# A change to a kernel

A Trainium2 kernel in raw Bass. Each change is traced through the code before it is run; then its result is given, and at the end why.

## The inputs

From the reference program:

~~~python
kernel_name = 'mk_vit_tower_d1_tok_img768_r4_48a25b'
~~~

The reference program's inputs, by name, type and shape:

~~~text
x: float32 [64, 3, 96, 96]
L0_tok_conv_w: float32 [192, 3, 16, 16]
L0_tok_conv_b: float32 [192]
L0_tok_pos_table: float32 [1024, 192]
L0_attn_Wq: float32 [192, 192]
L0_attn_Wk: float32 [192, 192]
L0_attn_bk: float32 [192]
L0_attn_Wv: float32 [192, 192]
L0_attn_bv: float32 [192]
L0_attn_gq: float32 [192]
L0_attn_gk: float32 [192]
L0_attn_Wo: float32 [192, 192]
L0_attn_bo: float32 [192]
L0_ffn_Ws: float32 [192, 9]
L0_ffn_bs: float32 [9]
L0_ffn_W1: float32 [9, 192, 768]
L0_ffn_b1: float32 [9, 768]
L0_ffn_W2: float32 [9, 768, 192]
L0_ffn_b2: float32 [9, 192]
~~~

## The kernel

This version passes the check below. Parts that the changes do not touch are left out, as marked.

~~~python
from contextlib import ExitStack
import concourse.bass as bass
from concourse import mybir
F32 = mybir.dt.float32
I32 = mybir.dt.int32
ALU = mybir.AluOpType
ACT = mybir.ActivationFunctionType
AX = mybir.AxisListType
P = 128
IMAGES, CHANNELS, SIDE = 64, 3, 96
PATCH = 16
GRID = SIDE // PATCH
SEQ = GRID * GRID
TOKENS = IMAGES * SEQ
TILES = TOKENS // P
D = 192
DB = D - P
# ... lines 18 to 25 stand in the diff
EXPERTS = 9
EPS = 1e-5
GROUPS = (TOKENS + (EXPERTS - 1) * (P - 1)) // P
AHEAD = 10
EARLY_ROWS = 4
ROW = D + 2
STEP_IMAGES = 2
ROW_PARTS = ((0, 2), (2, 8), (8, TILES))
STEPS = IMAGES // STEP_IMAGES
BASES_FIRST = 12
PAIR_STEPS = STEPS // 2
SPREAD_LAG, SCORE_LAG, WEIGH_LAG = 6, 7, 8
# ... lines 38 to 57 stand in the diff
    with ExitStack() as ctx:
        def sb(name, cols, dt=F32):
# ... lines 60 to 66 stand in the diff
        B2 = sb("B2", EXPERTS * D)
        H = sb("H", TILES * D)
        QK = sb("QK", 4 * TOKENS)
        CST = sb("CST", NCONST)
        WO = sb("WO", 2 * D)
        WR = sb("WR", 2 * EXPERTS)
# ... lines 73 to 77 left out
        IDS = sb("IDS", TILES, I32)
# ... lines 79 to 81 left out
        def const(name, rows=P):
            a, b = CONSTS[name]
            return CST[0:rows, a:b]
        ARENA = sb("ARENA", 5800)
        marks = [0]
        def cut(n):
            a = marks[0]
            marks[0] += n
            assert marks[0] <= 5800
            return ARENA[:, a:a + n]
        PT = [cut(KC * P) for _ in range(2)]
# ... lines 93 to 99 stand in the diff
        XR = [cut(D) for _ in range(2)]
        at = marks[0]
        XF = [cut(ROW) for _ in range(2)]
# ... lines 103 to 105 left out
        OR = [cut(2 * P) for _ in range(2)]
        BASE = [cut(D) for _ in range(4)]
        RT = cut(8 * TE)
# ... lines 109 to 115 stand in the diff
        W1R = ring(0, 2 * DFF)
# ... lines 117 to 130 stand in the diff
        MVQK = [sb(f"MVQK{i}", 4) for i in range(2)]
        RSH = [sb(f"RSH{i}", 1) for i in range(2)]
        RSQK = [sb(f"RSQK{i}", 2) for i in range(2)]
# ... lines 134 to 138 left out
        QA, QB = QK[:, 0:TOKENS], QK[:, TOKENS:2 * TOKENS]
        KA, KB = QK[:, 2 * TOKENS:3 * TOKENS], QK[:, 3 * TOKENS:4 * TOKENS]
# ... lines 141 to 150 left out
        gains_in = sem("gains_in")
        conv_w_in = sem("conv_w_in")
        qkv_w_in = sem("qkv_w_in")
        mixer_w_in = sem("mixer_w_in")
        expert_w_in = sem("expert_w_in")
# ... lines 156 to 161 stand in the diff
        h_stats = sem("h_stats")
        h_aggr = sem("h_aggr")
# ... lines 164 to 170 left out
        v_copied = sem("v_copied")
# ... lines 172 to 175 left out
        qk_normed = sem("qk_normed")
        qkT_done = sem("qkT_done")
        qkT_copied = sem("qkT_copied")
# ... lines 179 to 183 left out
        max_ready = sem("max_ready")
        s_shifted = sem("s_shifted")
        exp_done = sem("exp_done")
        denom = sem("denom")
        v2_in = [sem(f"v2_in{i}") for i in range(2)]
        vs_ready = sem("vs_ready")
        pv_done = sem("pv_done")
        o_copied = sem("o_copied")
        or_ready = sem("or_ready")
        w_done = sem("w_done")
# ... lines 194 to 232 left out
        def stages(s, lags, counts):
            return [s - lag if 0 <= s - lag < count else None for lag, count in zip(lags, counts)]
        def two_by_two(e, step, lags, tiles, after=None, counts=None, start=0, outside=0):
            counts = counts or [tiles] * len(lags)
            last = max(lags)
            end = max(lag + count for lag, count in zip(lags, counts))
            first = max(last + 2, outside)
            first += (tiles - first) % 2
            assert start <= first < tiles <= min(lag + count for lag, count in zip(lags, counts))
            for s in range(start, first):
                step(0, stages(s, lags, counts))
            with e.Fori(0, (tiles - first) // 2) as i:
                for u in range(2):
                    step(i, [first + u - lag for lag in lags])
            for s in range(tiles, end):
# ... lines 248 to 253 stand in the diff
            def h_rows(t0, t1):
                return slice(t0 * D, t1 * D)
            def load_rows(part):
                t0, t1 = ROW_PARTS[part]
                sp.dma_start(H[:, h_rows(t0, t1)], pos[:, h_rows(t0, t1)]).then_inc(pos_in[part], 16)
            sp.dma_start(PT[0], patches[0]).then_inc(patch_in[0], 16)
            sp.dma_start(CW, conv_w).then_inc(conv_w_in, 16)
            sp.dma_start(CB[:], conv_b).then_inc(pos_in[0], 16)
            load_rows(0)
            sp.dma_start(PT[1], patches[1]).then_inc(patch_in[1], 16)
            sp.dma_start(CST[:], consts).then_inc(consts_in, 16)
# ... lines 265 to 273 left out
            def load_up(e):
                cols = bass.ds(e * DFF, DFF)
                sp.dma_start(W1A[:, cols], w1[:, cols]).then_inc(expert_w_in, 16)
                sp.dma_start(W1B[0:DB + 1, cols], w1_rest[:, cols]).then_inc(expert_w_in, 16)
            def load_down(e):
                cols = bass.ds(e * FC * D, FC * D)
                sp.dma_start(W2[:, cols], w2[:, cols]).then_inc(expert_w_in, 16)
            def v2_load(p, i, k):
                sp.wait_ge(v_stored[0], 16 * (i + (k + 2) // 2 + 1))
                sp.wait_ge(v_stored[1], 16 * (i + (k + 1) // 2 + 1))
                for par in range(2):
# ... lines 285 to 303 stand in the diff
                    t, par, half = tile_at(i, kp)
                    load_patch(t, par)
# ... lines 306 to 313 left out
            two_by_two(sp, load_step, (0, 4, SPREAD_LAG + 2, TILES - EXPERTS), TILES,
                       counts=(TILES, TILES, PAIR_STEPS, EXPERTS))
# ... lines 316 to 338 left out
        def _(pe):
            ident = const("ident")
            def conv(i, k):
# ... lines 342 to 345 left out
                for c in range(KC):
                    last = pe.matmul(bank[0][:, 0:D], PT[par][:, c * P:c * P + P], CW[:, c * D:c * D + D],
                                     start=c == 0, stop=c == KC - 1)
                last.then_inc(conv_done, 1)
# ... lines 350 to 352 left out
            def transpose_xn(i, k):
                t, par, half = tile_at(i, k)
                pe.wait_ge(xn_ready, t + 1)
                if k == 0:
                    pe.wait_ge(consts_in, 16)
# ... lines 358 to 363 stand in the diff
                if k == 0:
                    pe.wait_ge(qkv_w_in, 32)
                    pe.wait_ge(set_up, 2)
                if k >= 1:
                    pe.wait_ge(qk_normed, t)
                x = XT[par]
                pe.matmul(bank[2][:, 0:2 * D], x[:, 0:P], WQKV[0][:, 0:2 * D], start=True, stop=False)
# ... lines 371 to 383 stand in the diff
                a = 2 * p + par
# ... lines 385 to 414 stand in the diff
                if kc is not None:
                    conv(i, kc)
# ... lines 417 to 420 left out
                if kq is not None:
                    transpose_qk(i, kq)
                if k_scores is not None:
                    scores(tile_at(i, k_scores)[0], 1, k_scores)
                if kp is not None:
                    project(i, kp)
                if k_weigh is not None and k_weigh != PAIR_STEPS - 1:
                    weigh_v(tile_at(i, k_weigh)[0], 1)
                if kx is not None:
                    transpose_xn(i, kx)
            def project_o(i, k):
# ... lines 432 to 445 stand in the diff
                    if guard and at == 0:
                        pe.wait_ge(gelu_done, 2 * n - 1 + g)
                    pe.matmul(bank[3 + g][:, at:at + P], first[:, c * P:c * P + P], x[:, 0:P], start=True, stop=False)
                    last = pe.matmul(bank[3 + g][:, at:at + P], rest[0:DB + 1, c * P:c * P + P], x[0:DB + 1, P:2 * P],
                                     start=False, stop=True)
                    if c % (FC // 2) == FC // 2 - 1:
                        last.then_inc(f1_done, 1)
            def ffn_down(n, par, expert, guard):
                if guard:
                    pe.wait_ge(y_used, n - 1)
                for c in range(FC):
                    if c % (FC // 2) == 0:
                        pe.wait_ge(gelu_done, 2 * n + 1 + c // (FC // 2))
                    last = pe.matmul(bank[6 + par][:, 0:D], HT[par][:, c * P:c * P + P], W2[:, bass.ds((expert * FC + c) * D, D)],
# ... lines 460 to 476 left out
            def mixer_step(i, ks):
                kw, k1, kr, kf, kh = ks
                if kf is not None:
                    t, par, half = tile_at(i, kf)
# ... lines 481 to 487 stand in the diff
                    project_o(i, kw)
# ... lines 489 to 507 left out
            def count_ranks(s):
                if s == TILES + 1:
# ... lines 510 to 513 left out
                    pe.matmul(bank[2][:, 0:TE], const("ones"), onehot, start=True, stop=True).then_inc(ranks_done, 1)
            mixer_lags = (0, 1, 2, AHEAD, AHEAD + 1)
            def mixer_beside(s):
                if s >= MIXER_START:
                    mixer_step(0, stages(s - MIXER_START, mixer_lags, [TILES] * 5))
                if s == PATCH_END - 1:
# ... lines 520 to 526 stand in the diff
                kt, kf, kh = ks
# ... lines 528 to 539 left out
            pe.wait_ge(set_up, 6)
            two_by_two(pe, group_step, (0, 1, 2), GROUPS)
        @block.scalar
        def _(act):
            def copy_xt(dst, src):
                act.activation(dst[:, 0:P], src[:, 0:P], ACT.Copy)
                return act.activation(dst[0:DB, P:2 * P], src[0:DB, P:2 * P], ACT.Copy)
            def exp_scores(p, par, k):
                a = 2 * p + par
# ... lines 549 to 561 stand in the diff
                    exp_scores(tile_at(i, k_exp)[0], 0, k_exp)
                if k_o is not None:
                    copy_o(tile_at(i, k_o)[0], 0)
# ... lines 565 to 575 stand in the diff
                    t, par, half = tile_at(i, kv)
                    act.wait_ge(v_done, t + 1)
                    if kv >= 2:
                        act.wait_ge(v_stored[par], 16 * half)
                    act.activation(VST[par], bank[3][:, 0:D], ACT.Copy).then_inc(v_copied, 1)
                if k_o is not None:
                    copy_o(tile_at(i, k_o)[0], 1)
                if kx is not None:
                    t, par, half = tile_at(i, kx)
                    act.wait_ge(xt_transposed, t + 1)
                    if kx >= 2:
# ... lines 587 to 594 left out
            def mixer_step(i, ks):
                ko, kx, kg = ks
# ... lines 597 to 599 left out
                if ko is not None:
                    t, par, half = tile_at(i, ko)
                    if ko == 0:
# ... lines 603 to 613 stand in the diff
                    if kx >= 2:
                        act.wait_ge(router_done, t - 1)
                    copy_xt(XT[par], bank[1]).then_inc(xt1_copied, 1)
                    copy_xt(XN2T[:, bass.ds(t * 2 * P, 2 * P)], bank[1]).then_inc(xn2t_saved, 1)
            def exp_logits(s):
                if s == TILES + 2:
                    act.wait_ge(log_shifted, 1)
                    act.activation(RT[:, 3 * TE:4 * TE], RT[:, 2 * TE:3 * TE], ACT.Exp).then_inc(log_exp, 1)
            mixer_lags = (0, 2, AHEAD + 1)
# ... lines 623 to 629 stand in the diff
            def copy_group(n, par):
                act.wait_ge(ffn_t_done, n + 1)
                copy_xt(XTF[par], bank[5]).then_inc(ffn_xt, 1)
            def group_step(i, ks):
                kx, kg = ks
# ... lines 635 to 645 left out
        def _(dve):
            def norm(dst, src, mv, rstd):
# ... lines 648 to 682 stand in the diff
                    t, par, half = tile_at(i, kn)
# ... lines 684 to 687 left out
                    norm(XN[par], H[:, bass.ds(t * D, D)], MVH[par], RSH[par][:, 0:1]).then_inc(xn_ready, 1)
                if kq is not None:
# ... lines 690 to 703 stand in the diff
                    if kh in (2, 4, 6, 8):
                        dve.wait_ge(h_set, t // 2 + 1)
                    elif kh == 10:
# ... lines 707 to 712 left out
                    dve.bn_stats(STH[:, :], H[:, bass.ds(t * D, D)]).then_inc(h_stats, 1)
# ... lines 714 to 717 left out
                if ks_ is not None:
                    t, par, half = tile_at(i, ks_)
                    dve.wait_ge(qk_done, t + 1)
                    for j in range(2):
                        last = dve.bn_stats(STQK[:, 6 * j:6 * j + 6], bank[2][:, j * D:j * D + D])
                    last.then_inc(qk_stats, 1)
                    dve.wait_ge(qk_stats, t + 1)
                    ride(dve)
                    for j in range(2):
                        last = dve.bn_aggr(MVQK[par][:, 2 * j:2 * j + 2], STQK[:, 6 * j:6 * j + 6])
                    last.then_inc(qk_aggr, 1)
# ... lines 729 to 735 stand in the diff
                    t, par, half = tile_at(i, kw)
                    if kw in (0, 2):
                        dve.wait_ge(kr_ready, STEPS if kw else STEPS - 4)
                    dve.tensor_copy(XN2T[DB:DB + 1, bass.ds(t * 2 * P + P, P)], const("ones")[DB:DB + 1])
                    dve.wait_ge(w_done, t + 1)
# ... lines 741 to 823 left out
                then(dve.tensor_tensor_scan(running, const("keep"), counts, 0.0, ALU.mult, ALU.add))
# ... lines 825 to 861 left out
            def after_routing(s):
# ... lines 863 to 867 left out
                if s >= TILES + 4:
# ... lines 869 to 871 left out
                    for t in range(first, min(first + 4, saved)):
                        base(t)
            mixer_lags = (0, 2, AHEAD + 1)
            def mixer_beside(s):
# ... lines 876 to 888 stand in the diff
                if kw is not None:
                    n, par, half = tile_at(i, kw)
                    copy_w1(n, par, True)
                if kh is not None:
# ... lines 893 to 897 left out
                    dve.tensor_tensor(YR[par], bank[6 + par][:, 0:D], B2[:, bass.ds(expert * D, D)], ALU.add).then_inc(y_used, 1)
# ... lines 899 to 901 left out
                    dve.tensor_scalar(YR[par], YR[par], SLOT_ROWS[:, bass.ds(n * 2, 1)], None, ALU.mult).then_inc(y_scaled, 1)
            two_by_two(dve, group_step, (0, 2), GROUPS, start=2)
        @block.gpsimd
        def _(pool):
            pool.memset(NEGHALF[:, :], -0.5).then_inc(zeroed, 1)
            def add_bias(t0, t1):
                h = H[:, t0 * D:t1 * D].rearrange("p (t d) -> p t d", d=D)
                pool.tensor_tensor(h, h, CB[:, :].unsqueeze(1).to_broadcast([P, t1 - t0, D]), ALU.add).then_inc(h_set, 1)
            pool.wait_ge(pos_in[0], 32)
            add_bias(0, 2)
            def spread(p, par, k):
# ... lines 913 to 929 stand in the diff
            def k_tiles(p, par):
                if isinstance(p, int):
# ... lines 932 to 938 stand in the diff
                    h = H[:, bass.ds(t * D, D)]
                    pool.tensor_tensor(h, h, XN[par], ALU.add).then_inc(h_plus_xn, 1)
                if k_spread is not None:
                    p = tile_at(i, k_spread)[0]
                    if k_spread == 0:
                        pool.wait_ge(gains_ready, 1)
                    pool.wait_ge(qkT_copied, k_tiles(p, 0))
# ... lines 946 to 955 left out
                if k_spread is not None:
                    p = tile_at(i, k_spread)[0]
                    pool.wait_ge(qkT_copied, k_tiles(p, 1))
                    spread(p, 1, k_spread)
                if kq is not None:
# ... lines 961 to 964 left out
                    ride(pool)
# ... lines 966 to 971 stand in the diff
                        if t == ROW_PARTS[part][0]:
                            pool.wait_ge(pos_in[part], 16)
# ... lines 974 to 980 stand in the diff
                pool.dma_start(packed.rearrange("(g p) d -> p g d", p=P),
                               zeros.unsqueeze(1).to_broadcast([P, GROUPS, ROW])).then_inc(packed_zeroed, 16)
            def mixer_step(i, ks):
                kh, = ks
                if kh is not None:
# ... lines 986 to 996 left out
                    rows = xn2_rows(t)[:, 0:D] if isinstance(t, int) else XN2_LATE[:, bass.ds((t - EARLY_ROWS) * ROW, D)]
                    pool.tensor_copy(rows, XR[par]).then_inc(xn2_saved, 1)
            mixer_lags = (0,)
# ... lines 1000 to 1008 stand in the diff
            pool.wait_ge(rows_tagged, 1)
            for t in range(TILES):
                pool.indirect_dma_start(packed, bass.IndirectOffsetOnAxis(ap=SLOT[:, t:t + 1], axis=0),
                                        xn2_rows(t), None,
                                        bounds_check=GROUPS * P - 1, oob_is_err=False).then_inc(scattered, 16)
            def group_step(i, ks):
                kh, = ks
# ... lines 1016 to 1018 left out
                pool.tensor_copy(ID[par][:, :], SLOT_ROWS[:, bass.ds(2 * n + 1, 1)].bitcast(I32)).then_inc(id_ready, 1)
# ... lines 1020 to 1031 left out
def _consts(np):
    c = np.zeros((P, NCONST), np.float32)
    def put(name, value):
        a, b = CONSTS[name]
        c[:, a:b] = value
# ... lines 1037 to 1039 left out
    put("first", np.arange(EXPERTS, 0, -1))
    put("thresholds", np.arange(TILES) * P)
# ... lines 1042 to 1050 stand in the diff
    at = np.searchsorted(edges, np.arange(0.0, 1.0 - 1e-06, 1.0 / GRID, dtype=np.float32), side="right")
    return (at[:, None] * POS_TABLE_SIDE + at).reshape(-1)
def kernel(**inputs):
# ... lines 1054 to 1057 left out
    def with_row(w, b):
        return np.concatenate([w, b[None]], axis=0)
# ... lines 1060 to 1070 stand in the diff
        "conv_w": g["L0_tok_conv_w"].reshape(D, KC, P).transpose(2, 1, 0).reshape(P, KC * D),
# ... lines 1072 to 1080 stand in the diff
        "w2": g["L0_ffn_W2"].reshape(EXPERTS, FC, P, D).transpose(2, 0, 1, 3).reshape(P, EXPERTS * FC * D),
        "b2": np.tile(g["L0_ffn_b2"].reshape(1, -1), (P, 1)),
# ... lines 1083 to 1092 left out
~~~

## The check

Each version is built for the chip and then run in the instruction-level simulator with its race detector on. The run must end, and the outputs must be finite and agree with the reference within bounds. A version can fail by a data race, a semaphore race, a deadlock, NaN or inf, wrong values, a read of memory that it has not written, or a refusal by the build. The simulator fills memory that was never written with NaN and refuses most reads of bytes that still belong to an earlier tile. The race detector takes semaphore waits and drains, with what follows from them, as order. Queue order serves between TensorE's matmuls and transposes, except in the row-tile case below; on another engine it does not order a compute instruction's write after an earlier compute instruction's read, whatever the distance. It also counts as data races, when nothing orders them, two engines on one PSUM bank and 32-partition quadrant, reads included; two matmuls from different row tiles of one tiling mode into one bank and quadrant; and two Pool instructions in which different Q7 cores both read or both write the same 16 partitions, the cores being counted from each operand's start partition. A wait on an engine's compute instruction covers its earlier compute instructions. Most reads of SBUF or PSUM bytes last written under another tensor's name are refused, padding included.

## Change 1, to the kernel above

~~~diff
--- before.py
+++ after.py
@@ -18,8 +18,10 @@
 PIXELS = CHANNELS * PATCH * PATCH
 KC = PIXELS // P
 HEADS, HD = 12, 16
-HEADS_A = P // HD
-PAIRS = HEADS // 2
+TRIPLE = 3
+TRIPLES = HEADS // TRIPLE
+TW = TRIPLE * HD
+OROWS = P - HD
 DFF = 768
 FC = DFF // P
 FH = DFF // 2
@@ -38,20 +40,20 @@
 MIXER_START = TILES + 2
 PATCH_END = WEIGH_LAG + PAIR_STEPS
 STEP_TOKENS = STEP_IMAGES * SEQ
-K2 = 2 * SEQ
+K3 = TRIPLE * SEQ
 TE = TILES * EXPERTS
 POS_TABLE_SIDE = 32
 CONSTS = {}
 _at = 0
 for _name, _n in (("ident", P), ("before", P), ("ones", P), ("first", EXPERTS), ("thresholds", TILES),
-                  ("groups", GROUPS), ("keep", TE), ("heads_a", HEADS_A), ("heads_b", HEADS - HEADS_A),
-                  ("parity", 2)):
+                  ("groups", GROUPS), ("keep", TE), ("heads", TRIPLE),
+                  ("places", TRIPLE)):
     CONSTS[_name] = (_at, _at + _n)
     _at += _n
 NCONST = _at
 def tile_at(i, k):
     return 2 * i + k, k % 2, i + k // 2
-def vit_kernel(nc, patches, conv_w, conv_b, pos, w_qkv, w_o, gq, gk, w_router, w1, w1_rest, w2, b2, consts, ids, out):
+def vit_kernel(nc, patches, conv_w, conv_b, pos, w_qkv, w_o, gains, w_router, w1, w1_rest, w2, b2, consts, ids, out):
     packed = nc.dram_tensor("packed_tokens", (GROUPS * P, ROW), F32, kind="Internal").ap()
     v_dram = nc.dram_tensor("v_rows", (TOKENS, D), F32, kind="Internal").ap()
     v_by_image = v_dram.rearrange("(n k) d -> k n d", k=SEQ)
@@ -60,7 +62,9 @@
             return ctx.enter_context(nc.sbuf_tensor(name, [P, cols], dt))
         def sem(name):
             return ctx.enter_context(nc.semaphore(name))
-        bank = [ctx.enter_context(nc.psum_tensor(f"bank{i}", [P, 512], F32)) for i in range(8)]
+        bank = [ctx.enter_context(nc.psum_tensor(f"bank{i}", [P, 512], F32)) for i in range(4)]
+        score_banks = [ctx.enter_context(nc.psum_tensor(f"score_banks{i}", [P, 2 * 512], F32)) for i in range(2)]
+        bank += [score_banks[i // 2][:, i % 2 * 512:i % 2 * 512 + 512] for i in range(4)]
         W1A = sb("W1A", EXPERTS * DFF)
         W1B = sb("W1B", EXPERTS * DFF)
         W2 = sb("W2", EXPERTS * FC * D)
@@ -93,7 +97,7 @@
         CW = cut(KC * D)
         WQKV = [cut(3 * D) for _ in range(2)]
         XN = [cut(D) for _ in range(2)]
-        QKN = [cut(2 * D) for _ in range(2)]
+        QKN = [cut(4 * P) for _ in range(2)]
         VST = [cut(D) for _ in range(2)]
         marks[0] = 0
         HT = [cut(DFF) for _ in range(2)]
@@ -109,7 +113,7 @@
         RINGS = sb("RINGS", 3600)
         def ring(at, n):
             return [RINGS[:, at + i * n:at + (i + 1) * n] for i in range(2)]
-        nk, ns = STEP_IMAGES * HEADS * SEQ, STEP_IMAGES * PAIRS * SEQ
+        nk, ns = 2 * STEP_IMAGES * K3, STEP_IMAGES * TRIPLES * SEQ
         KR = ring(0, nk)
         SB = ring(2 * nk, ns)
         PR = ring(2 * (nk + ns), ns)
@@ -117,14 +121,14 @@
         XTF = ring(4 * DFF, 2 * P)
         XT = [sb(f"XT{i}", 2 * P) for i in range(2)]
         V2 = [sb(f"V2{i}", STEP_IMAGES * D) for i in range(2)]
-        VS = [sb(f"VS{i}", STEP_IMAGES * D) for i in range(2)]
-        NP2 = STEP_IMAGES * PAIRS
+        VS = [sb(f"VS{i}", STEP_IMAGES * TRIPLES * DB) for i in range(2)]
+        NP2 = STEP_IMAGES * TRIPLES
         MX = sb("MX", NP2)
         SM = sb("SM", NP2)
         RC = sb("RC", NP2)
-        R2 = sb("R2", 2 * NP2)
+        R2 = [sb(f"R2{i}", TRIPLE * NP2) for i in range(2)]
         GAIN = sb("GAIN", 4)
-        GM = sb("GM", HEADS)
+        GM = sb("GM", 2 * TRIPLE)
         STH = sb("STH", 6)
         STQK = sb("STQK", 12)
         MVH = [sb(f"MVH{i}", 2) for i in range(2)]
@@ -156,6 +160,7 @@
         patch_in = [sem(f"patch_in{i}") for i in range(2)]
         gains_ready = sem("gains_ready")
         set_up = sem("set_up")
+        cleared = sem("cleared")
         h_set = sem("h_set")
         conv_done = sem("conv_done")
         h_added = sem("h_added")
@@ -248,6 +253,12 @@
                 step(0, stages(s, lags, counts))
                 if after:
                     after(s)
+        def one_by_one(step, lags, tiles, after=None, counts=None, start=0):
+            counts = counts or [tiles] * len(lags)
+            for s in range(start, max(lag + count for lag, count in zip(lags, counts))):
+                step(0, stages(s, lags, counts))
+                if after and s >= tiles:
+                    after(s)
         block = ctx.enter_context(nc.Block())
         @block.sync
         def _(sp):
@@ -285,19 +296,16 @@
                     a = 2 * p + par
                     if k >= 1:
                         sp.wait_ge(vs_ready, a - 1)
-                    for copy in range(2):
+                    for copy in range(TRIPLE):
                         sp.dma_start(V2[par][copy * SEQ:copy * SEQ + SEQ, :].rearrange("p (n d) -> p n d", n=STEP_IMAGES),
                                      v_by_image[:, bass.ds(a * STEP_IMAGES, STEP_IMAGES), :]).then_inc(v2_in[par], 16)
             def load_step(i, ks):
                 kp, kv, k2, ke = ks
                 if kp == 4:
                     load_rows(2)
-                    for row, g in enumerate((gq, gk)):
-                        sp.dma_start(GAIN[:, row:row + 1], g[0:P]).then_inc(gains_in, 16)
-                        sp.dma_start(GAIN[0:DB, 2 + row:3 + row], g[P:D]).then_inc(gains_in, 16)
+                    sp.dma_start(GAIN[:], gains).then_inc(gains_in, 16)
                 if kp == 7:
-                    for dst, src in ((WO[:, 0:D], w_o[0:P]), (WO[0:DB + 1, D:2 * D], w_o[P:D + 1]),
-                                     (WR[:, 0:EXPERTS], w_router[0:P]), (WR[0:DB + 1, EXPERTS:2 * EXPERTS], w_router[P:D + 1])):
+                    for dst, src in ((WO[:], w_o), (WR[:, 0:EXPERTS], w_router[0:P]), (WR[0:DB + 1, EXPERTS:2 * EXPERTS], w_router[P:D + 1])):
                         sp.dma_start(dst, src).then_inc(mixer_w_in, 16)
                     sp.dma_start(IDS[:], ids).then_inc(mixer_w_in, 16)
                 if kp is not None and kp >= 2:
@@ -358,6 +366,7 @@
                 if k >= 3:
                     pe.wait_ge(qkT_copied, t - 2)
                 transpose_tile(XN[par], bank[1]).then_inc(xt_transposed, 1)
+            weighed, projected = [0], [0]
             def project(i, k):
                 t, par, half = tile_at(i, k)
                 pe.wait_ge(xt_copied, t + 1)
@@ -371,13 +380,16 @@
                 pe.matmul(bank[2][:, 0:2 * D], x[0:DB + 1, P:2 * P], WQKV[1][0:DB + 1, 0:2 * D], start=False, stop=True).then_inc(qk_done, 1)
                 if k >= 1:
                     pe.wait_ge(v_copied, t)
+                if weighed[0]:
+                    pe.wait_ge(o_copied, weighed[0])
                 pe.matmul(bank[3][:, 0:D], x[:, 0:P], WQKV[0][:, 2 * D:3 * D], start=True, stop=False)
                 pe.matmul(bank[3][:, 0:D], x[0:DB + 1, P:2 * P], WQKV[1][0:DB + 1, 2 * D:3 * D], start=False, stop=True).then_inc(v_done, 1)
+                projected[0] = t + 1
             def transpose_qk(i, k):
                 t, par, half = tile_at(i, k)
                 pe.wait_ge(qk_normed, t + 1)
                 pe.wait_ge(xt_copied, min(t + 3, TILES) if isinstance(t, int) else t + 3)
-                for j in range(3):
+                for j in range(4):
                     last = pe.transpose(bank[1][:, j * P:j * P + P], QKN[par][:, j * P:j * P + P], ident)
                 last.then_inc(qkT_done, 1)
             def scores(p, par, k):
@@ -385,30 +397,30 @@
                 pe.wait_ge(kr_ready, a + 1)
                 if k >= 1:
                     pe.wait_ge(s_shifted, a - 1)
-                ka = KR[par][:, 0:STEP_IMAGES * HEADS_A * SEQ]
-                kb = KR[par][0:DB, STEP_IMAGES * HEADS_A * SEQ:]
-                for n in range(STEP_IMAGES):
-                    for j in range(PAIRS):
-                        if j < HEADS_A // 2:
-                            at = n * HEADS_A * SEQ + j * K2
-                            keys, queries = ka[:, at:at + K2], QA[:, bass.ds(a * STEP_TOKENS + n * SEQ, SEQ)]
-                        else:
-                            at = n * (HEADS - HEADS_A) * SEQ + (j - HEADS_A // 2) * K2
-                            keys, queries = kb[:, at:at + K2], QB[0:DB, bass.ds(a * STEP_TOKENS + n * SEQ, SEQ)]
-                        o = (n * PAIRS + j) * SEQ
-                        last = pe.matmul(bank[4 + par][0:K2, o:o + SEQ], keys, queries, start=True, stop=True)
+                for c in range(2):
+                    for n in range(STEP_IMAGES):
+                        m, to = c * STEP_IMAGES + n, (n * 2 + c) * SEQ
+                        for b in range(2):
+                            rows = slice(b * DB, b * DB + TW)
+                            queries = QK[rows, c * TOKENS + a * STEP_TOKENS + n * SEQ:c * TOKENS + a * STEP_TOKENS + (n + 1) * SEQ]
+                            last = pe.matmul(score_banks[par][0:K3, b * 512 + to:b * 512 + to + SEQ],
+                                             KR[par][rows, m * K3:(m + 1) * K3], queries, start=True, stop=True)
                 last.then_inc(scores_done, 1)
             def weigh_v(p, par):
                 a = 2 * p + par
                 pe.wait_ge(vs_ready, a + 1)
-                pe.wait_ge(o_copied, a + 1)
-                for n in range(STEP_IMAGES):
-                    for j in range(PAIRS):
-                        at = n * PAIRS + j
-                        row = 32 * (j % 4)
-                        col = (j // 4) * STEP_TOKENS + n * SEQ
-                        last = pe.matmul(bank[6 + par][row:row + 32, col:col + SEQ], VS[par][0:K2, at * 32:at * 32 + 32],
-                                         PR[par][0:K2, at * SEQ:at * SEQ + SEQ], start=True, stop=True)
+                pe.wait_ge(v_copied, projected[0])
+                if a >= 1:
+                    pe.wait_ge(o_copied, a)
+                weighed[0] = a + 1
+                for c in range(2):
+                    for n in range(STEP_IMAGES):
+                        for b in range(2):
+                            at = (n * TRIPLES + 2 * c + b) * DB
+                            m = b * 2 * STEP_IMAGES + n * 2 + c
+                            col = D + c * STEP_TOKENS + n * SEQ
+                            last = pe.matmul(bank[3][b * DB:b * DB + DB, col:col + SEQ], VS[par][0:K3, at:at + DB],
+                                             PR[par][0:K3, m * SEQ:(m + 1) * SEQ], start=True, stop=True)
                 last.then_inc(pv_done, 1)
             def patch_step(i, ks):
                 kc, kq, kp, kx, k_scores, k_weigh = ks
@@ -432,14 +444,14 @@
                 t, par, half = tile_at(i, k)
                 pe.wait_ge(or_ready, t + 1)
                 if k == 0:
-                    pe.wait_ge(mixer_w_in, 16 * 5)
+                    pe.wait_ge(mixer_w_in, 16 * 4)
                     pe.wait_ge(set_up, 4)
                     pe.wait_ge(h_added, TILES)
                 if k >= 1:
                     pe.wait_ge(h2_added, t)
                 o = OR[par]
-                pe.matmul(bank[0][:, 0:D], o[:, 0:P], WO[:, 0:D], start=True, stop=False)
-                pe.matmul(bank[0][:, 0:D], o[0:DB + 1, P:2 * P], WO[0:DB + 1, D:2 * D], start=False, stop=True).then_inc(w_done, 1)
+                pe.matmul(bank[0][:, 0:D], o[0:OROWS, 0:P], WO[0:OROWS, 0:D], start=True, stop=False)
+                pe.matmul(bank[0][:, 0:D], o[0:OROWS + 1, P:2 * P], WO[0:OROWS + 1, D:2 * D], start=False, stop=True).then_inc(w_done, 1)
             def ffn_up(n, x, first, rest, guard):
                 for c in range(FC):
                     g, at = c // (FC // 2), c % (FC // 2) * P
@@ -481,7 +493,7 @@
                     if kf == 0:
                         pe.wait_ge(v_copied, TILES)
                         pe.wait_ge(expert_w_in, 16 * (3 * EXPERTS + 1))
-                        pe.wait_ge(o_copied, STEPS + 2)
+                        pe.wait_ge(o_copied, STEPS)
                     pe.wait_ge(xn2t_saved, t + 1)
                     ffn_up(t, XN2T[:, bass.ds(t * 2 * P, 2 * P)], W1A, W1B, kf >= 1)
                 if kw is not None:
@@ -520,7 +532,7 @@
                     weigh_v(PAIR_STEPS - 1, 1)
             pe.sem_inc(qkT_done, 2)
             pe.wait_ge(conv_w_in, 16)
-            two_by_two(pe, patch_step, (0, 4, 2, 1, SCORE_LAG, WEIGH_LAG), TILES,
+            one_by_one(patch_step, (0, 4, 2, 1, SCORE_LAG, WEIGH_LAG), TILES,
                        counts=(TILES,) * 4 + (PAIR_STEPS,) * 2, after=mixer_beside)
             two_by_two(pe, mixer_step, mixer_lags, TILES, count_ranks, start=PATCH_END - MIXER_START)
             def group_step(i, ks):
@@ -549,13 +561,14 @@
                 act.wait_ge(s_shifted, a + 1)
                 if k >= 1:
                     act.wait_ge(pv_done, a - 1)
-                act.activation(PR[par][0:K2, :], SB[par][0:K2, :], ACT.Exp, scale=HD ** -0.5).then_inc(exp_done, 1)
+                act.activation(PR[par][0:K3, :], SB[par][0:K3, :], ACT.Exp, scale=HD ** -0.5).then_inc(exp_done, 1)
             def copy_o(p, par):
                 a = 2 * p + par
                 act.wait_ge(pv_done, a + 1)
-                act.activation(QA[:, bass.ds(a * STEP_TOKENS, STEP_TOKENS)], bank[6 + par][:, 0:STEP_TOKENS], ACT.Copy)
-                act.activation(QB[0:DB, bass.ds(a * STEP_TOKENS, STEP_TOKENS)],
-                               bank[6 + par][0:DB, STEP_TOKENS:2 * STEP_TOKENS], ACT.Copy).then_inc(o_copied, 1)
+                o = QK[0:OROWS, 0:2 * TOKENS].rearrange("p (c n) -> p c n", c=2)
+                act.activation(o[:, :, bass.ds(a * STEP_TOKENS, STEP_TOKENS)],
+                               bank[3][0:OROWS, D:D + 2 * STEP_TOKENS].rearrange("p (c n) -> p c n", c=2),
+                               ACT.Copy).then_inc(o_copied, 1)
             def patch_step(i, ks):
                 kx, kv, kq, k_exp, k_o = ks
                 if k_exp is not None:
@@ -565,11 +578,9 @@
                 if kq is not None:
                     t, par, half = tile_at(i, kq)
                     act.wait_ge(qkT_done, t + 3)
-                    qk = QK[:, :].rearrange("p (j g n) -> p j g n", j=2, g=2)
-                    act.activation(qk[:, :, 0, bass.ds(t * P, P)],
-                                   bank[1][:, 0:4 * P].rearrange("p (j n) -> p j n", j=2)[:, :, 0:P], ACT.Copy)
-                    act.activation(QB[0:DB, bass.ds(t * P, P)], bank[1][0:DB, P:2 * P], ACT.Copy)
-                    act.activation(KB[0:DB, bass.ds(t * P, P)], bank[1][DB:P, P:2 * P], ACT.Copy).then_inc(qkT_copied, 1)
+                    qk = QK[:, :].rearrange("p (j n) -> p j n", j=4)
+                    act.activation(qk[:, :, bass.ds(t * P, P)], bank[1][:, 0:4 * P].rearrange("p (j n) -> p j n", j=4),
+                                   ACT.Copy).then_inc(qkT_copied, 1)
                 if k_exp is not None:
                     exp_scores(tile_at(i, k_exp)[0], 1, k_exp)
                 if kv is not None:
@@ -603,11 +614,12 @@
                         act.wait_ge(v_done, TILES)
                     if ko <= AHEAD:
                         last = ((t + 1) * P - 1) // STEP_TOKENS
-                        act.wait_ge(o_copied, last + 3)
+                        act.wait_ge(o_copied, last + 1)
                     if ko >= 2:
                         act.wait_ge(w_done, t - 1)
-                    act.activation(OR[par][:, 0:P], QA[:, bass.ds(t * P, P)], ACT.Copy)
-                    act.activation(OR[par][0:DB, P:2 * P], QB[0:DB, bass.ds(t * P, P)], ACT.Copy).then_inc(or_ready, 1)
+                    o = QK[0:OROWS, 0:2 * TOKENS].rearrange("p (c n) -> p c n", c=2)
+                    act.activation(OR[par][0:OROWS, :].rearrange("p (c n) -> p c n", c=2), o[:, :, bass.ds(t * P, P)],
+                                   ACT.Copy).then_inc(or_ready, 1)
                 if kx is not None:
                     t, par, half = tile_at(i, kx)
                     act.wait_ge(xt1_done, t + 1)
@@ -623,7 +635,6 @@
             def mixer_beside(s):
                 if s >= MIXER_START - 1:
                     mixer_step(0, stages(s - MIXER_START + 1, mixer_lags, [TILES] * 3))
-            act.sem_inc(o_copied, 2)
             two_by_two(act, patch_step, (1, 2, 4, SCORE_LAG, WEIGH_LAG), TILES,
                        counts=(TILES,) * 3 + (PAIR_STEPS,) * 2, after=mixer_beside)
             two_by_two(act, mixer_step, mixer_lags, TILES, exp_logits, start=PATCH_END - MIXER_START + 1)
@@ -648,35 +659,38 @@
                 return dve.tensor_scalar(dst, src, mv[:, 0:1], rstd, ALU.subtract, ALU.mult)
             for par in range(2):
                 dve.memset(XT[par][DB:DB + 1, P:2 * P], 1.0).then_inc(set_up, 1)
+                dve.memset(QKN[par], 0.0).then_inc(cleared, 1)
+                dve.memset(VS[par][:, :], 0.0).then_inc(cleared, 1)
+            dve.wait_ge(cleared, 4)
             dve.wait_ge(h_set, 1)
             def attention_step(i, m, k_max, d, k_share):
                 if k_share is not None:
                     p = tile_at(i, k_share)[0]
                     a = 2 * p + d
                     dve.wait_ge(exp_done, a + 1)
-                    dve.reduce_sum(SM[0:K2, :], PR[d][0:K2, :].rearrange("p (m q) -> p m q", q=SEQ), axis=AX.X).then_inc(denom, 1)
+                    dve.reduce_sum(SM[0:K3, :], PR[d][0:K3, :].rearrange("p (m q) -> p m q", q=SEQ), axis=AX.X).then_inc(denom, 1)
                 if k_max is not None:
                     b = 2 * tile_at(i, k_max)[0] + m
                     dve.wait_ge(scores_done, b + 1)
-                    dve.reduce_max(MX[0:K2, :], bank[4 + m][0:K2, 0:NP2 * SEQ].rearrange("p (m q) -> p m q", q=SEQ), axis=AX.X).then_inc(max_ready, 1)
+                    scored = score_banks[m][0:K3, :].rearrange("p (b n) -> p b n", b=2)[:, :, 0:ns // 2]
+                    scored = scored.rearrange("p b (m q) -> p b m q", q=SEQ)
+                    top = MX[0:K3, :].rearrange("p (b m) -> p b m", b=2)
+                    dve.reduce_max(top, scored, axis=AX.X).then_inc(max_ready, 1)
                 if k_share is not None:
                     dve.wait_ge(denom, 3 * a + 1)
-                    dve.reciprocal(RC[0:K2, :], SM[0:K2, :]).then_inc(denom, 1)
+                    dve.reciprocal(RC[0:K3, :], SM[0:K3, :]).then_inc(denom, 1)
                 if k_max is not None:
                     dve.wait_ge(max_ready, b + 1)
-                    dve.tensor_tensor(SB[m][0:K2, :].rearrange("p (m q) -> p m q", q=SEQ),
-                                      bank[4 + m][0:K2, 0:NP2 * SEQ].rearrange("p (m q) -> p m q", q=SEQ),
-                                      MX[0:K2, :].unsqueeze(2).to_broadcast([K2, NP2, SEQ]), ALU.subtract).then_inc(s_shifted, 1)
+                    dve.tensor_tensor(SB[m][0:K3, :].rearrange("p (b m q) -> p b m q", b=2, q=SEQ), scored,
+                                      top.unsqueeze(3).to_broadcast([K3, 2, NP2 // 2, SEQ]), ALU.subtract).then_inc(s_shifted, 1)
                 if k_share is not None:
                     dve.wait_ge(denom, 3 * a + 2)
-                    dve.tensor_tensor(R2[0:K2, :].rearrange("p (m h) -> p m h", h=2),
-                                      RC[0:K2, :].unsqueeze(2).to_broadcast([K2, NP2, 2]),
-                                      const("parity", K2).unsqueeze(1).to_broadcast([K2, NP2, 2]), ALU.mult).then_inc(denom, 1)
-                    dve.wait_ge(denom, 3 * a + 3)
-                    dve.wait_ge(v2_in[d], 32 * (p + 1))
-                    dve.tensor_tensor(VS[d][0:K2, :].rearrange("p (m d) -> p m d", d=HD),
-                                      V2[d][0:K2, :].rearrange("p (m d) -> p m d", d=HD),
-                                      R2[0:K2, :].unsqueeze(2).to_broadcast([K2, 2 * NP2, HD]), ALU.mult).then_inc(vs_ready, 1)
+                    if k_share >= 1:
+                        dve.wait_ge(vs_ready, a - 1)
+                    shape = [K3, 2, NP2 // 2, TRIPLE]
+                    dve.tensor_tensor(R2[d][0:K3, :].rearrange("p (m b h) -> p b m h", b=2, h=TRIPLE),
+                                      RC[0:K3, :].rearrange("p (b m) -> p b m", b=2).unsqueeze(3).to_broadcast(shape),
+                                      const("places", K3).unsqueeze(1).unsqueeze(1).to_broadcast(shape), ALU.mult).then_inc(denom, 1)
             def patch_step(i, ks):
                 kh, kn, ks_, kq, k_max, k_share = ks
                 if kn is not None:
@@ -690,14 +704,18 @@
                     t, par, half = tile_at(i, kq)
                     dve.wait_ge(qk_rstd, t + 1)
                     dve.wait_ge(qkT_done, t + 1)
-                    norm(QKN[par][:, 0:D], bank[2][:, 0:D], MVQK[par][:, 0:2], RSQK[par][:, 0:1])
-                    norm(QKN[par][:, D:2 * D], bank[2][:, D:2 * D], MVQK[par][:, 2:4], RSQK[par][:, 1:2]).then_inc(qk_normed, 1)
+                    for j in range(2):
+                        padded = QKN[par][:, 2 * j * P:2 * (j + 1) * P].rearrange("p (t w) -> p t w", t=TRIPLES)[:, :, 0:TW]
+                        last = norm(padded, bank[2][:, j * D:j * D + D].rearrange("p (t w) -> p t w", t=TRIPLES),
+                                    MVQK[par][:, 2 * j:2 * j + 2], RSQK[par][:, j:j + 1])
+                    last.then_inc(qk_normed, 1)
                 if kh == 4:
                     dve.wait_ge(consts_in, 16)
-                    dve.wait_ge(gains_in, 64)
-                    dve.tensor_scalar(GM[:, 0:HEADS_A], const("heads_a"), GAIN[:, 0:1], GAIN[:, 1:2], ALU.mult, ALU.mult)
-                    dve.tensor_scalar(GM[0:DB, HEADS_A:HEADS], const("heads_b", DB), GAIN[0:DB, 2:3], GAIN[0:DB, 3:4],
-                                      ALU.mult, ALU.mult).then_inc(gains_ready, 1)
+                    dve.wait_ge(gains_in, 16)
+                    for c in range(2):
+                        last = dve.tensor_scalar(GM[:, c * TRIPLE:(c + 1) * TRIPLE], const("heads"), GAIN[:, c:c + 1],
+                                                 GAIN[:, 2 + c:3 + c], ALU.mult, ALU.mult)
+                    last.then_inc(gains_ready, 1)
                 attention_step(i, 0, k_max, 1, k_share)
                 if kh is not None:
                     t, par, half = tile_at(i, kh)
@@ -729,7 +747,7 @@
             def mixer_step(i, ks):
                 kw, kl, kh = ks
                 if kw == PATCH_END - MIXER_START:
-                    dve.wait_ge(o_copied, STEPS + 2)
+                    dve.wait_ge(o_copied, STEPS)
                     for par in range(2):
                         dve.memset(XTF[par][DB:DB + 1, P:2 * P], 1.0).then_inc(set_up, 1)
                 if kw is not None:
@@ -876,13 +894,13 @@
                 if s == MIXER_START - 1:
                     dve.wait_ge(v_done, TILES)
                     for par in range(2):
-                        dve.memset(OR[par][DB:DB + 1, P:2 * P], 1.0).then_inc(set_up, 1)
+                        dve.memset(OR[par][P - 32:P, P:2 * P], 1.0).then_inc(set_up, 1)
                     dve.wait_ge(h_plus_xn, TILES)
                 if s >= MIXER_START:
                     mixer_step(0, stages(s - MIXER_START, mixer_lags, [TILES] * 3))
             two_by_two(dve, patch_step, (0, 1, 2, 3, SCORE_LAG, WEIGH_LAG), TILES,
                        counts=(TILES,) * 4 + (PAIR_STEPS,) * 2, after=mixer_beside)
-            dve.wait_ge(mixer_w_in, 16 * 5)
+            dve.wait_ge(mixer_w_in, 16 * 4)
             two_by_two(dve, mixer_step, mixer_lags, TILES, after_routing, start=PATCH_END - MIXER_START)
             def group_step(i, ks):
                 kw, kh = ks
@@ -913,17 +931,21 @@
                 a = 2 * p + par
                 if k >= 1:
                     pool.wait_ge(scores_done, a - 1)
-                width = HEADS_A * SEQ
-                for n in range(STEP_IMAGES):
-                    pool.tensor_tensor(KR[par][:, n * width:(n + 1) * width].rearrange("p (h q) -> p h q", q=SEQ),
-                                       KA[:, bass.ds(a * STEP_TOKENS + n * SEQ, SEQ)].unsqueeze(1).to_broadcast([P, HEADS_A, SEQ]),
-                                       GM[:, 0:HEADS_A].unsqueeze(2).to_broadcast([P, HEADS_A, SEQ]), ALU.mult)
-                base, hb = STEP_IMAGES * width, HEADS - HEADS_A
-                for n in range(STEP_IMAGES):
-                    last = pool.tensor_tensor(KR[par][0:DB, base + n * hb * SEQ:base + (n + 1) * hb * SEQ].rearrange("p (h q) -> p h q", q=SEQ),
-                                              KB[0:DB, bass.ds(a * STEP_TOKENS + n * SEQ, SEQ)].unsqueeze(1).to_broadcast([DB, hb, SEQ]),
-                                              GM[0:DB, HEADS_A:HEADS].unsqueeze(2).to_broadcast([DB, hb, SEQ]), ALU.mult)
+                for c in range(2):
+                    keys = QK[:, bass.ds((2 + c) * TOKENS + a * STEP_TOKENS, STEP_TOKENS)].rearrange("p (n k) -> p n k", k=SEQ)
+                    shape = [P, STEP_IMAGES, TRIPLE, SEQ]
+                    last = pool.tensor_tensor(KR[par][:, c * nk // 2:(c + 1) * nk // 2].rearrange("p (n h k) -> p n h k", h=TRIPLE, k=SEQ),
+                                              keys.unsqueeze(2).to_broadcast(shape),
+                                              GM[:, c * TRIPLE:(c + 1) * TRIPLE].unsqueeze(1).unsqueeze(3).to_broadcast(shape), ALU.mult)
                 last.then_inc(kr_ready, 1)
+            def share(p, par):
+                a = 2 * p + par
+                pool.wait_ge(denom, 3 * a + 3)
+                pool.wait_ge(v2_in[par], 16 * TRIPLE * (p + 1))
+                pool.tensor_tensor(VS[par][0:K3, :].rearrange("p (m w) -> p m w", w=DB)[:, :, 0:TW].rearrange("p m (h d) -> p m h d", d=HD),
+                                   V2[par][0:K3, :].rearrange("p (m h d) -> p m h d", h=TRIPLE, d=HD),
+                                   R2[par][0:K3, :].rearrange("p (m h) -> p m h", h=TRIPLE).unsqueeze(3).to_broadcast([K3, NP2, TRIPLE, HD]),
+                                   ALU.mult).then_inc(vs_ready, 1)
             def tiles_of(p, par):
                 return -(-(2 * p + par + 1) * STEP_TOKENS // P)
             in_loop = range(2, TILES - SPREAD_LAG)
@@ -932,7 +954,9 @@
                     return tiles_of(p, par)
                 return p + max(tiles_of(q, par) - q for q in in_loop)
             def patch_step(i, ks):
-                kh, kq, kx, k_spread = ks
+                kh, kq, kx, k_spread, k_share0, k_share1 = ks
+                if k_share1 is not None:
+                    share(tile_at(i, k_share1)[0], 1)
                 if kx is not None:
                     t, par, half = tile_at(i, kx)
                     pool.wait_ge(xn_ready, t + 1)
@@ -966,6 +990,8 @@
                     pool.tensor_scalar(VE[:, 1:3], MVQK[par].rearrange("p (j s) -> p j s", s=2)[:, :, 1], EPS, None, ALU.add).then_inc(ve_qk, 1)
                     pool.wait_ge(ve_qk, t + 1)
                     pool.tensor_tensor(RSQK[par][:, :], VE[:, 1:3], NEGHALF[:, 0:2], ALU.pow).then_inc(qk_rstd, 1)
+                if k_share0 is not None:
+                    share(tile_at(i, k_share0)[0], 0)
                 if kh is not None and kh <= 7:
                     t = 2 * kh + 2
                     for part in (1, 2):
@@ -974,7 +1000,7 @@
                     add_bias(t, t + 2)
             def zero_packed():
                 zeros = RINGS[:, 4 * DFF - ROW:4 * DFF]
-                pool.wait_ge(o_copied, STEPS + 2)
+                pool.wait_ge(o_copied, STEPS)
                 pool.memset(zeros[:, 0:D + 1], 0.0).then_inc(zeroed, 1)
                 pool.memset(zeros[:, D + 1:ROW].bitcast(I32), TOKENS).then_inc(zeroed, 1)
                 pool.wait_ge(zeroed, 3)
@@ -1000,9 +1026,9 @@
             def mixer_beside(s):
                 if s >= MIXER_START:
                     mixer_step(0, stages(s - MIXER_START, mixer_lags, [TILES]))
-            two_by_two(pool, patch_step, (0, 2, 1, SPREAD_LAG), TILES, counts=(TILES,) * 3 + (PAIR_STEPS,),
-                       after=mixer_beside)
-            two_by_two(pool, mixer_step, mixer_lags, TILES, start=SPREAD_LAG + PAIR_STEPS - MIXER_START,
+            two_by_two(pool, patch_step, (0, 2, 1, SPREAD_LAG, SCORE_LAG, WEIGH_LAG), TILES,
+                       counts=(TILES,) * 3 + (PAIR_STEPS,) * 3, after=mixer_beside)
+            two_by_two(pool, mixer_step, mixer_lags, TILES, start=PATCH_END - MIXER_START,
                        outside=EARLY_ROWS + 1)
             pool.wait_ge(packed_zeroed, 16)
             pool.wait_ge(slots_ready, 1)
@@ -1042,9 +1068,8 @@
     put("groups", np.arange(GROUPS))
     put("keep", np.tile(np.arange(TILES) > 0, EXPERTS))
     row = np.arange(P)[:, None]
-    put("heads_a", row // HD == np.arange(HEADS_A))
-    put("heads_b", row // HD == np.arange(HEADS - HEADS_A))
-    put("parity", row // SEQ == np.arange(2))
+    put("heads", row % DB // HD == np.arange(TRIPLE))
+    put("places", row // SEQ == np.arange(TRIPLE))
     return c
 def _position_rows(np):
     edges = np.arange(1.0 / POS_TABLE_SIDE, 1.0, 1.0 / POS_TABLE_SIDE, dtype=np.float32)
@@ -1060,11 +1085,17 @@
     x = g["x"].reshape(IMAGES, CHANNELS, GRID, PATCH, GRID, PATCH).transpose(1, 3, 5, 0, 2, 4)
     x = x.reshape(KC, P, TILES, P).transpose(2, 1, 0, 3).reshape(TILES, P, KC * P)
     zero = np.zeros((D,), np.float32)
-    w_k = with_row(g["L0_attn_Wk"].T, g["L0_attn_bk"])
-    w_qkv = np.concatenate([with_row(g["L0_attn_Wq"].T, zero), w_k[:, P:D], w_k[:, 0:P],
+    w_qkv = np.concatenate([with_row(g["L0_attn_Wq"].T, zero), with_row(g["L0_attn_Wk"].T, g["L0_attn_bk"]),
                             with_row(g["L0_attn_Wv"].T, g["L0_attn_bv"])], axis=1)
     pos = g["L0_tok_pos_table"][_position_rows(np)]
     pos = np.tile(pos, (IMAGES, 1)).reshape(TILES, P, D).transpose(1, 0, 2).reshape(P, TILES * D)
+    def padded(w):
+        out = np.zeros((TRIPLES, DB, w.shape[1]), np.float32)
+        out[:, 0:TW] = w.reshape(TRIPLES, TW, -1)
+        return out.reshape(2, P, -1)
+    w_o = padded(g["L0_attn_Wo"].T)
+    w_o[1, OROWS] = g["L0_attn_bo"]
+    gains = np.concatenate([padded(g[n][:, None])[c] for n in ("L0_attn_gq", "L0_attn_gk") for c in range(2)], axis=1)
     w1 = g["L0_ffn_W1"].transpose(1, 0, 2).reshape(D, EXPERTS * DFF)
     arrays = {
         "patches": x,
@@ -1072,9 +1103,8 @@
         "conv_b": np.tile(g["L0_tok_conv_b"], (P, 1)),
         "pos": pos,
         "w_qkv": w_qkv,
-        "w_o": with_row(g["L0_attn_Wo"].T, g["L0_attn_bo"]),
-        "gq": g["L0_attn_gq"][:, None],
-        "gk": g["L0_attn_gk"][:, None],
+        "w_o": w_o.transpose(1, 0, 2).reshape(P, 2 * D),
+        "gains": gains,
         "w_router": with_row(g["L0_ffn_Ws"], g["L0_ffn_bs"]),
         "w1": w1[0:P],
         "w1_rest": with_row(w1[P:D], g["L0_ffn_b1"].reshape(-1)),
~~~

### Trace

**1. Hunks in order.**
- Constants: PAIRS gives way to TRIPLE=3, TRIPLES=4, TW=48, OROWS=112; K3=108. Consts become `heads`, `places`; the arguments take `gains`.
- PSUM: banks 0-3 stay single; `score_banks` are two double banks, aliased as bank[4..7].
- ARENA: QKN grows to 512 columns each. RINGS: nk=432, ns=288. VS is 512 columns, NP2=8, R2 doubled, GM 6.
- Semaphore `cleared`; helper `one_by_one`.
- SP: three V2 copies, one gains load, one WO load.
- PE: project, transpose_qk (4 blocks), scores, weigh_v into bank 3, project_o with 112 rows, unrolled patch loop.
- ACT: exp on 108 rows, copy_o, QK copy, OR copy; `sem_inc(o_copied, 2)` removed, its waits now STEPS, last+1, a and, in project, `weighed[0]`.
- DVE: clears, attention_step, padded norms, GM, wider OR memset.
- Pool: spread, new `share`, patch lags, start of the mixer loop.
- Host: padded w_o, gains, unpermuted w_qkv.

**2. Space.** TILES=18, KC=6. ARENA: PT 1536 + CW 1152 + WQKV 1152 + XN 384 + QKN 1024 + VST 384 = 5632, under 5800. RINGS: 2·432+4·288 = 2016, under 3600. PSUM: 4 + 2·2 = 8 banks.

**3. Layout of heads.** Triple t=2c+b goes to QKN column 64t. After transposition, block c holds b=0 at partitions 0-47 and b=1 at 64-111. KR index m=c·2+n: `c * nk // 2` = 216c, plus 108n, matches `m * K3`. Scores land at b·512+(n·2+c)·36, so SB index is b·4+n·2+c. R2 order "(m b h)" gives 3(4n+2c+b)+h, and V2's (m h d) has m=4n+t. weigh_v reads VS at (4n+2c+b)·64 and PR at b·4+2n+c. All agree. The w_o padding puts the bias at row 112 of block 1, matched by `o[0:OROWS + 1, P:2 * P]`.

**4. Row tiles in scores.** Operands start at partitions 0 and 64 with 48 rows, hence two row tiles. The PSUM page forbids two row tiles of one tiling mode in one bank and quadrant at the same time. Here b=0 writes the first bank of the pair and b=1 the second; `b * 512 + to` closes it. Reuse waits on `s_shifted, a - 1`, so DVE has finished both banks.

**5. Bank 3 shared by V and PV.** Step s=12: weigh(8) waits for v_copied ≥ projected=10+1-1... the value needs correcting: step 11 projects tile 9, so projected=10. V tile 9 is copied by ACT in its step 11. Then project(10) waits for o_copied ≥ 9, that is copy_o(8), which follows weigh(8). weigh(9) waits for v_copied 11 and o_copied 9. ACT copies V tile 10 before `copy_o(..., 1)`. Neither a bank collision nor a cycle appears. The call of weigh_v for par 0 is in lines 417-420, left out. Column tiles 0 and 64 hold disjoint quadrants, each `weigh_v` matmul is its own group, and none comes between V's two matmuls, so has_written is harmless.

**6. VS, R2, V2.** Who writes VS columns 48-63 of each block? `dve.memset(VS[par][:, :], 0.0)`, followed by `wait_ge(cleared, 4)`; Pool sees it through denom. Can Pool's write of VS overtake the weigh of a-2? `denom, 3 * a + 3` follows exp_done a+1, which followed `pv_done, a - 1`. R2[d] is rewritten after `vs_ready, a - 1`. V2: 48(p+1) matches three DMAs. QKN padding comes from its memset, ordered with the norms by the same wait.

**7. Progress of the new Pool work.** At Pool step s, share1 handles a=2s-15 and share0 a=2s-14. DVE's R2 write for a=2s-14 waits for vs_ready 2s-15, which means share 2s-16, done in Pool step s-1. PE's weigh(2s-16) needs vs_ready 2s-15, also from step s-1. No cycle is seen. The second attention_step call is left out; only p=s-7 with d=0 keeps the denom counts monotonic.

**8. Output ring OR.** Old code set only row 64 of the second half, while ACT wrote rows 0-63: disjoint. New DVE line: `dve.memset(OR[par][P - 32:P, P:2 * P], 1.0)` covers partitions 96-127. New ACT line: `act.activation(OR[par][0:OROWS, :]...)` covers partitions 0-111, both halves. They overlap on partitions 96-111, columns 128-255. Start 96 with 32 partitions is a quadrant start. What orders the two writes?

**9. Following that for OR[0].** DVE issues the memset in mixer_beside at s=MIXER_START-1=19, after its patch_step 19, waiting on `v_done, TILES`. ACT runs ko=0 in mixer_beside at s=19, because its test is `s >= MIXER_START - 1`. ACT's waits there: `v_done, TILES`; `o_copied, last + 1` with last=127//72=1, so 2, its own event; no w_done wait as ko<2. Earlier in step 19, ACT waited for s_shifted 2·12+2=26. DVE raises that inside patch_step 19, before the memset. v_done 18 comes from project(17), which waits for qk_normed 17, the norm of tile 16 in DVE step 19: again before the memset. Both engines are released by the same v_done, and neither waits on the other. `set_up, 4` is waited on by PE only, and orders PE's read, not ACT's write. Lines 597-599 of ACT's mixer_step are left out; the printed ko==0 branch has only v_done.

**10. OR[1].** ko=1 is at ACT s=20, after s_shifted 28 from DVE step 20, which follows both memsets; a wait on an engine's compute instruction covers its earlier compute instructions. Only OR[0] stays open. If the memset lands last, heads' rows 96-111 of tile 0 become 1.0, so the overlap also matters to values.

**11. Remaining places.** mixer_w_in: WO, two WR pieces, IDS = 4 DMAs, matching 16·4. gains_in 16 is one DMA. ACT's single QK copy reads all 512 columns of bank 1, all written by four transposes. Pool's operands all start at partition 0 and touch no PSUM.

**12. Weighing.** The unordered write pair on OR[0], DVE memset against ACT copy, exists on every schedule from the printed waits. The detector would meet it near step 19, before any output is compared. No earlier fault was found. Forecast: a data race in SBUF.

Verdict before the run: it fails with a data race (chance of passing: 8 in 100).

### Result

The version deadlocked.

~~~text
DeadlockException: Deadlock detected!
simulate(): machine quiescent with 10 timeline(s) still parked — deadlock:
  Core 0: ACT waits for PE, PE waits for ACT.
  The program has branches, so an instruction said to be still to come may never run.
  Core 0: ACT is stuck at I-2970 (Activation, kernel.py:564): pv_done (Sem147) is 1 and must be >= 2. PE I-694 (Matmult, kernel.py:422) would add 1, but comes 8 instructions after I-686, where PE is stuck; 30 more instructions would add to it.
  Core 0: PE is stuck at I-686 (EventSemaphore, just before kernel.py:422): v_copied (Sem126) is 6 and must be >= 7. ACT I-2973 (Activation, kernel.py:591) would add 1, but comes 2 instructions after I-2970, where ACT is stuck; 5 more instructions would add to it.
  Core 0: DVE is stuck at I-3804 (TensorReduce, kernel.py:671): exp_done (Sem142) is 3 and must be >= 4. ACT I-2970 (Activation, kernel.py:564) would add 1, but ACT is stuck at it; 16 more instructions would add to it.
  Core 0: PL is stuck at I-5138 (EventSemaphore, just before kernel.py:945): denom (Sem143) is 9 and must be >= 12. DVE I-3804 (TensorReduce, kernel.py:671) would add 1, but DVE is stuck at it; 50 more instructions would add to it.
  Core 
~~~

## Trying a fix

ACT's exp for a=3 waits `pv_done, a - 1`, 2, and finds 1. PE's weigh for a=1 would give it, but its new `pe.wait_ge(v_copied, projected[0])` asks 7 and finds 6: step 8 has just projected V tile 6. ACT copies that tile only after the par 1 exp, closing the cycle. DVE (`exp_done` 3 of 4) and PL (`denom` 9 of 12) follow; the message is cut after that. The wait protects bank 3, so it stays; ACT must copy V before that exp. Weigh a=0 needs only step 7's copy. Separately, steps 8 and 9 expose a second fault: ACT's OR[0] copy and DVE's memset overlap at partitions 96-111 unordered. The copy needs `set_up` 4 first, so this is mended too.

~~~diff
--- before.py
+++ after.py
@@ -582,6 +582,4 @@
                     act.activation(qk[:, :, bass.ds(t * P, P)], bank[1][:, 0:4 * P].rearrange("p (j n) -> p j n", j=4),
                                    ACT.Copy).then_inc(qkT_copied, 1)
-                if k_exp is not None:
-                    exp_scores(tile_at(i, k_exp)[0], 1, k_exp)
                 if kv is not None:
                     t, par, half = tile_at(i, kv)
@@ -590,4 +588,6 @@
                         act.wait_ge(v_stored[par], 16 * half)
                     act.activation(VST[par], bank[3][:, 0:D], ACT.Copy).then_inc(v_copied, 1)
+                if k_exp is not None:
+                    exp_scores(tile_at(i, k_exp)[0], 1, k_exp)
                 if k_o is not None:
                     copy_o(tile_at(i, k_o)[0], 1)
@@ -613,4 +613,5 @@
                     if ko == 0:
                         act.wait_ge(v_done, TILES)
+                        act.wait_ge(set_up, 4)
                     if ko <= AHEAD:
                         last = ((t + 1) * P - 1) // STEP_TOKENS
~~~

In each step, project now needs only the par 0 output copy, already issued, so V is copied, the par 1 weigh runs, and the par 1 exp follows. At step 19 DVE's memsets need v_done 18 and earlier exps, nothing behind ACT's new set_up wait. Ones stay in row 112 while the head rows overwrite 96-111. No memory is added. Left-out lines or a third hidden race remain the risk; passing is likelier than not. Chance of passing: 77 in 100.

The patched version passed the check.

The run confirms the patched version as a whole; it was not run on a chip, and neither mend was tested alone. The patch cures the deadlock and orders the `OR` writes. It gives up having the par 1 exp ahead of the V copy, and the first `OR` copy ahead of the memsets. "project now needs only the par 0 output copy" is false: it also waits `xt_copied`, `qk_normed` and `v_copied`. The call of weigh a=0 is in left-out lines, but the message, with `pv_done` 1 while `v_copied` is 6, shows that it passed on step 7's copy.

## Why change 1 failed

Each engine executes its waits in program order. The original kernel had the same ACT order, but PV went to `bank[6 + par]`, so `weigh_v` did not wait on `v_copied`. The same waits would hang a chip too (not run). For `OR`, two engines' writes to the same bytes need a wait between them. Before the change, the memset and the copy touched disjoint partitions in the second half of `OR`.

The trace in hindsight. Step 5 went wrong. It placed the V copy "before `copy_o(..., 1)`" and concluded that "Neither a bank collision nor a cycle appears". It never tested the call printed just above that copy, `exp_scores(..., 1, k_exp)`. In its own step 12 of the schedule, PE's weigh(9) needs `v_copied` 11, while ACT's exponential for a=11 needs `pv_done` 10, which weigh(9) gives. Step 7 looked for cycles among Pool, DVE and PE only.

The forecast of a data race near step 19 therefore fails, since the run stops at step 8.

The second fault, in steps 8 to 10, remains plausible by the printed waits, though no run shows it. The patched version does not have it: `act.wait_ge(set_up, 4)` puts ACT's first OR copy after both `OR` memsets, two counts coming from `XT` and two from `OR`.

To carry over. When a change adds a cross-engine wait, list every wait that stands before the needed increment on the engine that must supply the count, in program order, and see whether one needs, directly or through another engine, an instruction now being held.
